# A change to a kernel

A Trainium2 kernel in Tile for eight cores. Each change is traced through the code before it is run; then its result is given, and at the end why.

## The inputs

From the reference program:

~~~python
kernel_name = 'mk_cond_seq_d1_seqx_r4_8a4a62'
~~~

The reference program's inputs, by name, type and shape, before any split over the cores:

~~~text
x: bfloat16 [16, 256, 256]
cond_1024: bfloat16 [16, 256]
L0_cond_adaln_mamba_w: bfloat16 [256, 768]
L0_cond_adaln_mamba_b: bfloat16 [768]
L0_cond_adaln_mlp_w: bfloat16 [256, 768]
L0_cond_adaln_mlp_b: bfloat16 [768]
L0_cond_mlp_w1: bfloat16 [256, 512]
L0_cond_mlp_w2: bfloat16 [256, 512]
L0_cond_mlp_w3: bfloat16 [512, 256]
L0_cond_fwd_in_w: bfloat16 [256, 1024]
L0_cond_fwd_xproj_w: bfloat16 [512, 640]
L0_cond_fwd_dt_bias: bfloat16 [512]
L0_cond_fwd_A_log: bfloat16 [512, 64]
L0_cond_fwd_D: bfloat16 [512]
L0_cond_fwd_out_w: bfloat16 [512, 256]
L0_cond_bwd_in_w: bfloat16 [256, 1024]
L0_cond_bwd_xproj_w: bfloat16 [512, 640]
L0_cond_bwd_dt_bias: bfloat16 [512]
L0_cond_bwd_A_log: bfloat16 [512, 64]
L0_cond_bwd_D: bfloat16 [512]
L0_cond_bwd_out_w: bfloat16 [512, 256]
~~~

## The kernel

This version passes the check below.

~~~python
from concourse import mybir
BF = mybir.dt.bfloat16
F32 = mybir.dt.float32
ALU = mybir.AluOpType
ACTF = mybir.ActivationFunctionType
ENG = mybir.EngineType
EPS = 1e-5
PRE = "L0_cond_"
DIRS = ("fwd", "bwd")
T = 512
L = 256
TC = 8
def input_shard_spec():
    ax = ("core_a", "core_b", "hbm")
    return {"x": (ax, None, None), "cond_1024": (ax, None)}
def kernel(tc, ins, outs):
    nc = tc.nc
    W = {k[len(PRE):]: v[:] for k, v in ins.items() if k.startswith(PRE)}
    x, cond, out = ins["x"][:], ins["cond_1024"][:], outs[0][:]
    with tc.sbuf_pool(name="const", bufs=1) as cp:
        IJ = cp.tile([128, 3, 128], BF, name="IJ")
        M16 = cp.tile([128, 16], BF, name="M16")
        maskq = cp.tile([128, 4], F32, name="maskq")
        M64 = cp.tile([128, 64], BF, name="M64")
        ones = cp.tile([1, 128], BF, name="ones")
        nc.gpsimd.memset(IJ[:], 0.0)
        def diag(ap, n, base, step):
            nc.gpsimd.affine_select(out=ap, in_=ap, pattern=[[step, n]], compare_op=ALU.not_equal, fill=1.0, base=base, channel_multiplier=1)
        diag(IJ[:, 0, :], 128, 0, -1)
        diag(IJ[:, 1, 0:64], 64, -63, 1)
        diag(IJ[:, 1, 64:128], 64, -127, 1)
        diag(IJ[:, 2, 64:128], 64, 0, -1)
        diag(IJ[:, 2, 0:64], 64, -64, -1)
        m16f = cp.tile([128, 16], F32, name="m16f")
        nc.vector.tensor_reduce(out=m16f[:], in_=IJ[:, 0, :].rearrange("p (l j) -> p j l", j=16), axis=mybir.AxisListType.X, op=ALU.add)
        nc.vector.tensor_copy(out=M16[:], in_=m16f[:])
        nc.vector.tensor_tensor(out=M64[:], in0=IJ[:, 0, 0:64], in1=IJ[:, 0, 64:128], op=ALU.add)
        nc.vector.tensor_reduce(out=maskq[:], in_=M64[:].rearrange("p (q e) -> p q e", q=4), axis=mybir.AxisListType.X, op=ALU.add)
        nc.gpsimd.memset(ones[:], 1.0)
        mhalf = cp.tile([128, 4], F32, name="mhalf")
        nc.gpsimd.memset(mhalf[:], -0.5)
        xt = cp.tile([128, 4, 256], BF, name="xt")
        ow, dD = {}, {}
        dtY = {}
        xs, sz, dtX, Ut, Ax, dcb, yg, CT, bc = {}, {}, {}, {}, {}, {}, {}, {}, {}
        for d in DIRS:
            xs[d] = cp.tile([128, 4, T], BF, name=f"xs_{d}")
            sz[d] = cp.tile([128, 4, T], BF, name=f"sz_{d}")
            dtX[d] = cp.tile([128, 8, 64], BF, name=f"dtX_{d}")
            dtY[d] = cp.tile([128, 8, L], BF, name=f"dtY_{d}")
            Ut[d] = cp.tile([128, 4, 512], BF, name=f"Ut_{d}")
            Ax[d] = cp.tile([128, 4, 8, 64], BF, name=f"Ax_{d}")
            CT[d] = cp.tile([128, L], BF, name=f"CT_{d}")
            bc[d] = cp.tile([128, 4, 128], BF, name=f"bc_{d}")
            ow[d] = cp.tile([128, 4, 256], BF, name=f"ow_{d}")
        diags = cp.tile([128, 4, 512], BF, name="diags")
        for f, d in enumerate(DIRS):
            dcb[d] = diags[:, f].rearrange("p (k t) -> p k t", k=4)
            dD[d] = diags[:, 2 + f].rearrange("p (k t) -> p k t", k=4)
        ysb = cp.tile([128, 8, 512], BF, name="ysb")
        Psel = cp.tile([128, 2, 2, 128], BF, name="Psel")
        g1 = cp.tile([128, 256], F32, name="g1")
        g2 = cp.tile([128, 256], F32, name="g2")
        m2 = cp.tile([128, 4, 2], F32, name="m2")
        CH = [TC] * 31 + [7]
        CT0 = [1 + sum(CH[:c]) for c in range(len(CH))]
        CHUNK = [0] + [c for c, n in enumerate(CH) for _ in range(n)]
        GN = [8 // n for n in CH]
        NB = [16 // g for g in GN]
        END = [sum(NB[:c + 1]) for c in range(len(CH))]
        ORDER = [(c, f, g0) for c in range(len(CH)) for f in range(2) for g0 in range(0, 8, GN[c])]
        Bx, E, A, Y, H, TMP, Cx = {}, {}, {}, {}, {}, {}, {}
        with (
            tc.sbuf_pool(name="early", bufs=1) as ep,
            tc.psum_pool(name="psA", bufs=3) as psA,
            tc.manual_schedule(engines={ENG.PE, ENG.DVE, ENG.Activation, ENG.Pool}),
        ):
            emitted = 0
            def make_B(d, tb, h, lo, hi, eng):
                if lo == 0:
                    Bx[d, tb, h] = ep.tile([128, 32, 64], BF, name=f"Bx_{d}", bufs=2)
                n = hi - lo
                eng.tensor_tensor(out=Bx[d, tb, h][:, lo:hi], in0=bc[d][:, tb, 0:64].unsqueeze(1).to_broadcast([128, n, 64]), in1=M64[:, 32 * h + lo:32 * h + hi].unsqueeze(2).to_broadcast([128, n, 64]), op=ALU.mult)
            def put_C(d, tb, h):
                view = Cx[d, h][:].rearrange("p (t s) -> p t s", s=65)[:, :, 32 * DIRS.index(d)]
                t0 = tb * 64 + h * 32
                nc.gpsimd.tensor_copy(out=view, in_=CT[d][:, t0:t0 + 32])
            def make_E(d, c, eng, lo=0, hi=8):
                if lo == 0:
                    E[d, c] = ep.tile([128, 8, TC, 16], BF, name=f"E_{d}", bufs=2)
                n, t0, w = CH[c], CT0[c], hi - lo
                eng.tensor_tensor(out=E[d, c][:, lo:hi, 0:n], in0=(dtX if t0 + n <= 64 else dtY)[d][:, lo:hi, t0:t0 + n].unsqueeze(3).to_broadcast([128, w, n, 16]), in1=M16[:].unsqueeze(1).unsqueeze(1).to_broadcast([128, w, n, 16]), op=ALU.mult)
            def bank(get=None):
                nonlocal emitted
                if emitted >= len(ORDER):
                    return
                c, f, g0 = ORDER[emitted]
                emitted += 1
                d, n = DIRS[f], CH[c]
                G = GN[c]
                if g0 == 0:
                    A[d, c] = ep.tile([128, TC, 512], BF, name=f"A_{d}", bufs=3)
                ag = get() if get else psA.tile([128, 512], F32, name="arg")
                for g in range(G):
                    for q in range(4):
                        for b in range(2):
                            R = slice((1 - b) * 64, (2 - b) * 64)
                            o = ag[b * 64:b * 64 + 64, g * 64 * n:(g + 1) * 64 * n].rearrange("p (t q e) -> p q t e", q=4, e=16)[:, q]
                            nc.tensor.matmul(o, lhsT=Ax[d][R, q, g0 + g, :], rhs=E[d, c][R, g0 + g, 0:n, :], start=True, stop=True)
                o = A[d, c][:, 0:n].rearrange("p t (g j e) -> p g j t e", g=4, j=2)[:, g0 % 4:g0 % 4 + G, g0 // 4]
                nc.scalar.activation(out=o, in_=ag[:, 0:G * n * 64].rearrange("p (g t e) -> p g t e", g=G, t=n), func=ACTF.Exp, scale=-1.0)
                if g0 + G == 8 and c + 2 < len(CH):
                    make_E(d, c + 2, nc.gpsimd)
            cb, zps = {}, {}
            adw, inx, inz, xpw, alog, dtb, Dk, adT, adr, hT, hTs, dtbf, dtb4 = {}, {}, {}, {}, {}, {}, {}, {}, {}, {}, {}, {}, {}
            for s in ("mamba", "mlp"):
                adw[s] = ep.tile([128, 2, 768], BF, name=f"adw_{s}")
                adT[s] = ep.tile([128, 4], BF, name=f"adT_{s}")
                adr[s] = ep.tile([1, 256], BF, name=f"adr_{s}")
            for d in DIRS:
                inz[d] = ep.tile([128, 4, 4, 64], BF, name=f"inz_{d}")
                hTs[d] = ep.tile([128, 2, T], BF, name=f"hTs_{d}")
                xpw[d] = ep.tile([128, 4, 640], BF, name=f"xpw_{d}")
                hT[d] = ep.tile([128, 2, 4, 2, 64], BF, name=f"hT_{d}")
                cb[d] = ep.tile([128, 4], F32, name=f"cb_{d}")
                Dk[d] = ep.tile([128, 4], BF, name=f"Dk_{d}")
            cT = ep.tile([128, 2, 2], BF, name="cT")
            cB = ep.tile([128, 2, 2, 64], BF, name="cB")
            dt = {"fwd": ysb[:, 4:8], "bwd": diags[:]}
            u = {d: ep.tile([128, 4, T], BF, name=f"u_{d}") for d in DIRS}
            def modvec(ps, s, m):
                for c in range(4):
                    o = ps[:, 2 * c:2 * c + 2]
                    for k in range(2):
                        nc.tensor.matmul(o, lhsT=adw[s][:, k, c * 128:(c + 1) * 128], rhs=cT[:, k, :], start=(k == 0), stop=(k == 1))
                pv = ps[:, 0:8].rearrange("p (c b) -> p c b", c=4)
                nc.vector.tensor_tensor(out=m[:], in0=pv, in1=adT[s][:].unsqueeze(2).to_broadcast([128, 4, 2]), op=ALU.add)
                nc.vector.tensor_scalar(out=m[:, 2:4, :], in0=m[:, 2:4, :], scalar1=1.0, scalar2=None, op0=ALU.add)
            def gate(s, g):
                ps = psA.tile([128, 512], F32, name="arg")
                for k in range(2):
                    nc.tensor.matmul(ps[:, :256], lhsT=cB[:, k].rearrange("p b i -> p (b i)"), rhs=adw[s][:, k, 512:768], start=(k == 0), stop=False)
                nc.tensor.matmul(ps[:, :256], lhsT=ones[:], rhs=adr[s][:], start=False, stop=True)
                nc.scalar.activation(out=g[:], in_=ps[:, :256], func=ACTF.Copy)
            def zpart(d, m, k4):
                k = k4 // 2
                if k4 == 0:
                    zps[d, m] = psA.tile([128, 512], F32, name="arg")
                ps = zps[d, m]
                for h in range(2):
                    q = slice(h * 64, h * 64 + 64)
                    src = hT[d][q, k].rearrange("p a b t -> p (a b t)") if k4 % 2 == h else hTs[d][q, k]
                    nc.tensor.matmul(ps[(1 - h) * 64:(2 - h) * 64, :], lhsT=inz[d][q, k4, m, :], rhs=src, start=(k4 == 0), stop=(k4 == 3))
                if k4 == 3:
                    nc.scalar.activation(out=sz[d][:, m, :], in_=ps[:], func=ACTF.Copy)
            def c_state(ps, d, lo, hi):
                for tb in range(lo, hi):
                    for b in range(2):
                        nc.tensor.matmul(ps[b * 64:(b + 1) * 64, tb * 64:(tb + 1) * 64], lhsT=bc[d][b * 64:(b + 1) * 64, tb, 64:128], rhs=IJ[b * 64:(b + 1) * 64, 0, b * 64:(b + 1) * 64], start=True, stop=True)
                nc.vector.tensor_copy(out=CT[d][:, lo * 64:hi * 64], in_=ps[:, lo * 64:hi * 64])
            with (
                tc.sbuf_pool(name="pre", bufs=1) as pp,
                tc.psum_pool(name="psP", bufs=5) as ps0,
            ):
                def misc():
                    return ps0.tile([128, 512], F32, name="misc")
                def load(eng, dst, src):
                    eng.dma_start(out=dst, in_=src)
                def kp(w):
                    return w.rearrange("(k p) n -> p k n", p=128)
                c2 = pp.tile([2, 256], BF, name="c2")
                for d in DIRS:
                    inx[d] = pp.tile([128, 2, 512], BF, name=f"inx_{d}")
                    alog[d] = pp.tile([128, 4, 64], BF, name=f"alog_{d}")
                    dtb4[d] = pp.tile([128, 128], BF, name=f"dtb4_{d}")
                    nc.gpsimd.memset(dtb4[d][:], 0.0)
                    dtb[d] = pp.tile([128, 4], BF, name=f"dtb_{d}")
                load(nc.sync, xt[0:64], x[0].rearrange("(k p) d -> p k d", p=64))
                load(nc.scalar, c2[:], cond)
                load(nc.scalar, xt[64:128], x[1].rearrange("(k p) d -> p k d", p=64))
                load(nc.sync, adw["mamba"][:], kp(W["adaln_mamba_w"]))
                load(nc.scalar, adT["mamba"][:], W["adaln_mamba_b"][0:512].rearrange("(k p) -> p k", p=128))
                for d in DIRS:
                    load(nc.sync, alog[d][:], kp(W[f"{d}_A_log"]))
                for d in DIRS:
                    load(nc.sync, inx[d][:], kp(W[f"{d}_in_w"][:, 0:512]))
                for d in DIRS:
                    load(nc.scalar, dtb[d][:], W[f"{d}_dt_bias"].rearrange("(k p) -> p k", p=128))
                for d in DIRS:
                    load(nc.sync, xpw[d][:], kp(W[f"{d}_xproj_w"]))
                for d in DIRS:
                    load(nc.sync, dtb4[d][0:4], W[f"{d}_dt_bias"].rearrange("(k p) -> k p", p=128))
                load(nc.sync, adw["mlp"][:], kp(W["adaln_mlp_w"]))
                for s in ("mamba", "mlp"):
                    load(nc.sync, adr[s][:], W[f"adaln_{s}_b"][512:768].unsqueeze(0))
                load(nc.sync, adT["mlp"][:], W["adaln_mlp_b"][0:512].rearrange("(k p) -> p k", p=128))
                for d in DIRS:
                    load(nc.sync, Dk[d][:], W[f"{d}_D"].rearrange("(k p) -> p k", p=128))
                for d in DIRS:
                    load(nc.sync, ow[d][:], kp(W[f"{d}_out_w"]))
                wz = ysb[:, 0, :]
                nc.vector.memset(wz, 0.0)
                def warm(n, cols=512):
                    ps = misc()
                    for _ in range(n):
                        nc.tensor.matmul(ps[:, 0:cols], lhsT=wz[:, 0:128], rhs=wz[:, 0:cols], start=True, stop=True)
                warm(8)
                S = pp.tile([128, 2, 2, 128], BF, name="S")
                nc.gpsimd.memset(S[:], 0.0)
                for b in range(2):
                    nc.gpsimd.tensor_copy(out=S[:, :, b, (1 - b) * 64:(2 - b) * 64], in_=IJ[:, 0].rearrange("p (j r) -> p j r", j=2))
                sel4 = pp.tile([128, 4, 128], BF, name="sel4")
                nc.gpsimd.tensor_copy(out=sel4[:], in_=IJ[:, 0, 0:4].unsqueeze(2).to_broadcast([128, 4, 128]))
                st = pp.tile([128, 4, 6], F32, name="st")
                mv = pp.tile([128, 4, 2], F32, name="mv")
                rs = pp.tile([128, 4], F32, name="rs")
                xn = pp.tile([128, 4, 256], BF, name="xn")
                ps = misc()
                for k in range(2):
                    nc.tensor.matmul(ps[:, 2 * k:2 * k + 2], lhsT=c2[:, k * 128:(k + 1) * 128], rhs=IJ[0:2, 2, 64:66], start=True, stop=True)
                for k in range(4):
                    nc.vector.bn_stats(out=st[:, k, :], in_=xt[:, k, :])
                for k in range(4):
                    nc.vector.bn_aggr(out=mv[:, k, :], in_=st[:, k, :])
                nc.vector.tensor_scalar(out=rs[:], in0=mv[:, :, 1], scalar1=EPS, scalar2=None, op0=ALU.add)
                nc.gpsimd.tensor_tensor(out=rs[:], in0=rs[:], in1=mhalf[:], op=ALU.pow)
                nc.vector.tensor_copy(out=cT[:], in_=ps[:, 0:4].rearrange("p (k b) -> p k b", k=2))
                for d in DIRS:
                    dtbf[d] = pp.tile([128, 4], F32, name=f"dtbf_{d}")
                    nc.vector.tensor_copy(out=dtbf[d][:], in_=dtb[d][:])
                m1 = pp.tile([128, 4, 2], F32, name="m1")
                for k in range(4):
                    nc.vector.tensor_scalar(out=xn[:, k, :], in0=xt[:, k, :], scalar1=mv[:, k, 0:1], scalar2=rs[:, k:k + 1], op0=ALU.subtract, op1=ALU.mult)
                warm(10)
                modvec(misc(), "mamba", m1)
                Ae = {d: pp.tile([128, 4, 64], BF, name=f"Ae_{d}") for d in DIRS}
                for d in DIRS:
                    nc.scalar.activation(out=Ae[d][:], in_=alog[d][:], func=ACTF.Exp)
                nc.scalar.preload_act_table(ACTF.Silu)
                raw = {}
                for d in DIRS:
                    ps = misc()
                    for jj in range(2):
                        for b in range(2):
                            nc.tensor.matmul(ps[:, jj * 256:(jj + 1) * 256], lhsT=S[:, jj, b, :], rhs=Ae[d][:].rearrange("p g s -> p (g s)"), start=(b == 0), stop=(b == 1))
                    raw[d] = ps
                warm(3)
                for f, d in enumerate(DIRS):
                    for dm in range(2):
                        ps = misc()
                        for tb in range(4):
                            o = (tb, 3 - tb)[f]
                            nc.tensor.matmul(ps[:, o * 128:(o + 1) * 128], lhsT=xn[:, tb, dm * 128:(dm + 1) * 128], rhs=IJ[:, f, :], start=True, stop=True)
                        for bp in range(2):
                            o = hT[d][:, dm, :, bp, :]
                            i_ = ps[:].rearrange("p (k b i) -> p k b i", k=4, b=2)[:, :, bp, :]
                            if bp == 0:
                                nc.vector.tensor_scalar(out=o, in0=i_, scalar1=m1[:, 2 + dm, bp:bp + 1], scalar2=m1[:, dm, bp:bp + 1], op0=ALU.mult, op1=ALU.add)
                            else:
                                nc.scalar.activation(out=o, in_=i_, func=ACTF.Identity, scale=m1[:, 2 + dm, bp:bp + 1], bias=m1[:, dm, bp:bp + 1])
                warm(3)
                def inproj(d, m):
                    ps = misc()
                    for k in range(2):
                        nc.tensor.matmul(ps[:], lhsT=inx[d][:, k, m * 128:(m + 1) * 128], rhs=hT[d][:, k].rearrange("p a b t -> p (a b t)"), start=(k == 0), stop=(k == 1))
                    nc.scalar.activation(out=xs[d][:, m, :], in_=ps[:], func=ACTF.Silu)
                for d in DIRS:
                    ps, raw[d] = raw[d], pp.tile([128, 512], BF, name=f"raw_{d}")
                    nc.vector.tensor_copy(out=raw[d][:], in_=ps[:])
                    for q in range(4):
                        nc.vector.tensor_scalar(out=Ax[d][:, q].rearrange("p g s -> p (g s)"), in0=raw[d][:], scalar1=maskq[:, q:q + 1], scalar2=None, op0=ALU.mult)
                for d in DIRS:
                    for m in range(4):
                        inproj(d, m)
                for d in DIRS:
                    for h in range(2):
                        nc.sync.dma_start(out=hTs[d][h * 64:(h + 1) * 64], in_=hT[d][(1 - h) * 64:(2 - h) * 64].rearrange("p k a b t -> p k (a b t)"))
                for d in DIRS:
                    for h in range(2):
                        Cx[d, h] = ep.tile([128, 32 * 65], BF, name=f"Cx_{d}{h}")
                        nc.gpsimd.memset(Cx[d, h][:], 0.0)
                def xproj(d, o, m, lo, hi, first=True):
                    for k in range(4):
                        nc.tensor.matmul(o, lhsT=xpw[d][:, k, m * 128:(m + 1) * 128], rhs=xs[d][:, k, lo:hi], start=(first and k == 0), stop=(k == 3 and (first or m == 3)))
                def bc_tok(d, lo, hi, ps=None):
                    ps = ps or misc()
                    for tb in range(lo, hi):
                        for k in range(4):
                            nc.tensor.matmul(ps[:, tb * 128:(tb + 1) * 128], lhsT=xs[d][:, k, tb * 128:(tb + 1) * 128], rhs=xpw[d][:, k, 512:640], start=(k == 0), stop=(k == 3))
                    nc.vector.tensor_copy(out=bc[d][:, lo:hi].rearrange("p a b -> p (a b)"), in_=ps[:, lo * 128:hi * 128])
                def permute0(d):
                    ps = misc()
                    for g in range(8):
                        tok = dt[d][:, g % 4, 0:128].rearrange("p (b i) -> p b i", b=2)
                        for b in range(2):
                            nc.tensor.matmul(ps[:, g * 64:(g + 1) * 64], lhsT=S[:, g // 4, b, :], rhs=tok[:, b, :], start=(b == 0), stop=(b == 1))
                    nc.vector.tensor_copy(out=dtX[d][:], in_=ps[:].rearrange("p (g t) -> p g t", g=8))
                for d in DIRS:
                    ps = misc()
                    nc.tensor.matmul(ps[:], lhsT=dtb4[d][:], rhs=sel4[:].rearrange("p a b -> p (a b)"), start=True, stop=False)
                    for m in range(4):
                        xproj(d, ps[:, m * 128:(m + 1) * 128], m, 0, 128, first=False)
                    nc.scalar.activation(out=dt[d][:, :, 0:128], in_=ps[:].rearrange("p (m t) -> p m t", m=4), func=ACTF.Softplus)
                nc.scalar.preload_act_table(ACTF.Exp)
                def xrest(ps, d, m, on_act):
                    xproj(d, ps[:, 0:384], m, 128, 512)
                    o = dt[d][:, m, 128:512]
                    if on_act:
                        nc.scalar.activation(out=o, in_=ps[:, 0:384], func=ACTF.Identity, bias=dtbf[d][:, m:m + 1])
                    else:
                        nc.vector.tensor_scalar(out=o, in0=ps[:, 0:384], scalar1=dtbf[d][:, m:m + 1], scalar2=None, op0=ALU.add)
                permute0("fwd")
                make_E("fwd", 0, nc.vector, 0, 2)
                make_E("fwd", 0, nc.vector, 2, 8)
                for d in DIRS:
                    bc_tok(d, 0, 1)
                permute0("bwd")
                for m in range(4):
                    xrest(misc(), "fwd", m, False)
                make_E("bwd", 0, nc.gpsimd)
                for d in DIRS:
                    make_E(d, 1, nc.gpsimd)
                for d in DIRS:
                    make_B(d, 0, 0, 0, 8, nc.gpsimd)
                for d in DIRS:
                    nc.vector.tensor_tensor(out=u[d][:, :, 0:128], in0=dt[d][:, :, 0:128], in1=xs[d][:, :, 0:128], op=ALU.mult)
                    for m in range(4):
                        nc.sync.dma_start_transpose(out=Ut[d][:, 0, m * 128:(m + 1) * 128], in_=u[d][:, m, 0:128])
                def bc_rest(ps, d):
                    bc_tok(d, 1, 4, ps)
                def first_pool(ps):
                    for d in DIRS:
                        put_C(d, 0, 0)
                        make_B(d, 0, 0, 8, 32, nc.gpsimd)
                side = {4: [(xrest, ("bwd", 0, False)), (bc_rest, ("fwd",)), (bc_rest, ("bwd",)), (xrest, ("bwd", 1, False))],
                        9: [(c_state, ("fwd", 0, 4)), (c_state, ("bwd", 0, 4)), (first_pool, ()), (xrest, ("bwd", 2, False)), (xrest, ("bwd", 3, False))]}
                for n in range(END[0]):
                    bank(misc if n in (0, 1, 5, 6, 10) else None)
                    for fn, args in side.get(n, []):
                        fn(*((None,) if fn is first_pool else (misc(),)), *args)
            with (
                tc.sbuf_pool(name="scan", bufs=1, reuse_waits="tile") as sp,
                tc.psum_pool(name="psS", bufs=2, reuse_waits="tile") as ps1,
            ):
                def outer(d, t):
                    H[d, t] = ps1.tile([128, 512], F32, name=f"H_{d}")
                    tb, tt = divmod(t, 64)
                    h, i = divmod(tt, 32)
                    for b in range(2):
                        q = slice(b * 64, b * 64 + 64)
                        nc.tensor.matmul(H[d, t][b * 64:b * 64 + 64, :], lhsT=Bx[d, tb, h][q, i, :], rhs=Ut[d][q, tb, :], start=True, stop=(t == 0))
                def cterm(t, f):
                    d = DIRS[f]
                    tb, tt = divmod(t, 64)
                    h, i = divmod(tt, 32)
                    j = t // 32
                    if j not in Y:
                        Y[j] = ps1.tile([128, 512], F32, name="Y", bufs=1)
                    for b in range(2):
                        q = slice(b * 64, b * 64 + 64)
                        nc.tensor.matmul(Y[j][(1 - b) * 64:(2 - b) * 64, :], lhsT=Cx[d, h][q, i * 64:(i + 1) * 64], rhs=TMP[d, t][q, :], start=(f == 0 and (t == 1 or i == 0)), stop=(f == 1 and i == 31))
                    if i == 31:
                        if f == 1:
                            nc.scalar.activation(out=ysb[:, j, :], in_=Y[j][:], func=ACTF.Copy)
                        if tb + 1 < 4:
                            make_B(d, tb + 1, h, 0, 32, nc.gpsimd)
                            put_C(d, tb + 1, h)
                for t in (1, 0):
                    for d in DIRS:
                        outer(d, t)
                pend = [(t, f) for t in range(1, L) for f in range(2)]
                hold = 0
                pe = act = 0.0
                def can_c(n):
                    return hold == 0 and pend and 2 * pend[0][0] + pend[0][1] <= n
                def next_c():
                    nonlocal hold, pe, act
                    ct, f = pend.pop(0)
                    cterm(ct, f)
                    pe += 0.26
                    if ct % 32 == 31 and f == 1:
                        act += 0.478
                        hold = 3
                def can_a(t):
                    return emitted < len(ORDER) and ORDER[emitted][0] <= CHUNK[t - 1] + 2
                def next_a():
                    nonlocal pe, act
                    bank()
                    pe += 0.26
                    act += 0.478
                def unit(t, f, goal, own):
                    nonlocal hold, pe, act
                    n = 2 * t + f
                    pe = max(0.0, pe - 0.602)
                    act = max(0.0, act - 0.602)
                    hold = max(0, hold - 1)
                    late = goal + 12 - emitted
                    def lag():
                        return n - 2 * pend[0][0] - pend[0][1] if can_c(n) else -1
                    if act <= 0.6 and can_a(t):
                        next_a()
                    own()
                    if act < 0.5 and late > 0 and lag() < 3 and pe < 0.4 and can_a(t):
                        next_a()
                    if lag() >= 0 and (pe < 0.55 or lag() >= 6):
                        next_c()
                    if lag() >= 0 and (pe < 0.66 or lag() >= 8):
                        next_c()
                    if zq and t > 40 and lag() < 1 and pe < (0.53 if late <= 0 else 0.27):
                        zpart(*zq[0])
                        pe += 0.26
                        act += 0.478 * (zq[0][2] == 3)
                        zq.pop(0)
                    elif emitted == len(ORDER) and not zq and ends and pe < 0.5:
                        fn, args = ends.pop(0)
                        fn(*args)
                        pe += 0.53
                def late_pool():
                    for d in DIRS:
                        put_C(d, 0, 1)
                        make_B(d, 0, 1, 0, 32, nc.gpsimd)
                def late_misc():
                    nc.gpsimd.memset(Psel[:], 0.0)
                    for f in range(2):
                        for h in range(2):
                            nc.gpsimd.tensor_copy(out=Psel[:, f, h].rearrange("p (b h i) -> p b h i", b=2, h=2)[:, :, h], in_=IJ[:, 2].rearrange("p (b h i) -> p b h i", b=2, h=2)[:, :, f])
                    nc.gpsimd.tensor_copy(out=cB[:], in_=cT[:].unsqueeze(3).to_broadcast([128, 2, 2, 64]))
                    for d in DIRS:
                        prod = sp.tile([128, 4, 64], F32, name=f"prod_{d}")
                        nc.gpsimd.tensor_tensor(out=prod[:], in0=bc[d][:, :, 0:64], in1=bc[d][:, :, 64:128], op=ALU.mult)
                        w = 32
                        while w:
                            o = prod[:, :, 0:w] if w > 1 else cb[d][:].unsqueeze(2)
                            nc.gpsimd.tensor_tensor(out=o, in0=prod[:, :, 0:w], in1=prod[:, :, w:2 * w], op=ALU.add)
                            w //= 2
                        nc.gpsimd.tensor_tensor(out=dcb[d][:], in0=IJ[:, 0:1, :].to_broadcast([128, 4, 128]), in1=cb[d][:].unsqueeze(2).to_broadcast([128, 4, 128]), op=ALU.mult)
                        nc.gpsimd.tensor_tensor(out=dD[d][:], in0=IJ[:, 0:1, :].to_broadcast([128, 4, 128]), in1=Dk[d][:].unsqueeze(2).to_broadcast([128, 4, 128]), op=ALU.mult)
                def modvec2():
                    modvec(psA.tile([128, 512], F32, name="arg"), "mlp", m2)
                zq = [(d, m, k4) for m in range(4) for d in DIRS for k4 in range(4)]
                ends = [(gate, ("mamba", g1)), (modvec2, ()), (gate, ("mlp", g2))]
                gated = False
                for t in range(1, L):
                    if t == 10:
                        late_pool()
                    if t == 20:
                        for e in DIRS:
                            nc.scalar.activation(out=dt[e][:, :, 128:512], in_=dt[e][:, :, 128:512], func=ACTF.Softplus)
                        nc.scalar.preload_act_table(ACTF.Exp)
                        act += 5.2
                        for e in DIRS:
                            for jj in range(2):
                                for b in range(2):
                                    src = dt[e][jj * 64:jj * 64 + 64].rearrange("p g (k b i) -> p (g k) b i", b=2, i=64)[:, :, b, :]
                                    dst = dtY[e][(1 - b) * 64:(2 - b) * 64, jj * 4:jj * 4 + 4, :].rearrange("p g (k i) -> p (g k) i", i=64)
                                    nc.sync.dma_start(out=dst, in_=src)
                        for e in DIRS:
                            for k4 in range(4):
                                for h in range(2):
                                    src = W[f"{e}_in_w"][k4 * 64:(k4 + 1) * 64, 512:1024].rearrange("r (m h e) -> r m h e", m=4, h=2)[:, :, 1 - h]
                                    nc.sync.dma_start(out=inz[e][h * 64:(h + 1) * 64, k4], in_=src)
                    if t == 26:
                        for e in DIRS:
                            nc.gpsimd.tensor_tensor(out=u[e][:, :, 128:512], in0=dt[e][:, :, 128:512], in1=xs[e][:, :, 128:512], op=ALU.mult)
                            for m in range(4):
                                nc.sync.dma_start_transpose(out=Ut[e][:, 1:4, m * 128:(m + 1) * 128], in_=u[e][:, m, 128:512])
                    if t == 100:
                        late_misc()
                    while emitted < END[CHUNK[t]]:
                        bank()
                    for f, d in enumerate(DIRS):
                        tmp = TMP[d, t] = sp.tile([128, 512], BF, name=f"tmp_{d}", bufs=6)
                        c = CHUNK[t]
                        i = t - CT0[c]
                        nc.vector.tensor_tensor(out=tmp[:], in0=H[d, t - 1][:], in1=A[d, c][:, i, :], op=ALU.mult)
                        if t + 1 < L:
                            for b in range(2):
                                q = slice(b * 64, b * 64 + 64)
                                nc.tensor.matmul(H[d, t][q, :], lhsT=IJ[q, 0, b * 64:b * 64 + 64], rhs=tmp[q, :], start=False, stop=True)
                        goal = END[c] + (NB[c + 1] * (2 * i + f + 1) // (2 * CH[c]) if c + 1 < len(CH) else 0)
                        unit(t, f, goal, (lambda: outer(d, t + 1)) if t + 2 < L else lambda: None)
                        if emitted == len(ORDER) and not zq and not gated:
                            gated = True
                            for e in DIRS:
                                nc.scalar.activation(out=sz[e][:], in_=sz[e][:], func=ACTF.Silu)
                while pend:
                    next_c()
                for args in zq:
                    zpart(*args)
                if not gated:
                    for e in DIRS:
                        nc.scalar.activation(out=sz[e][:], in_=sz[e][:], func=ACTF.Silu)
                for fn, args in ends:
                    fn(*args)
        with (
            tc.sbuf_pool(name="tail", bufs=1, reuse_waits="tile") as tp,
            tc.psum_pool(name="psT", bufs=8, reuse_waits="tile") as ps2,
        ):
            def tmisc():
                return ps2.tile([128, 512], F32, name="tmisc")
            w1 = tp.tile([128, 2, 512], BF, name="w1")
            w2 = tp.tile([128, 2, 512], BF, name="w2")
            w3 = tp.tile([128, 4, 256], BF, name="w3")
            nc.sync.dma_start(out=w1[:], in_=W["mlp_w1"].rearrange("(k p) n -> p k n", p=128))
            nc.sync.dma_start(out=w2[:], in_=W["mlp_w2"].rearrange("(k p) n -> p k n", p=128))
            nc.sync.dma_start(out=w3[:], in_=W["mlp_w3"].rearrange("(k p) n -> p k n", p=128))
            for d in DIRS:
                yg[d] = tp.tile([128, 4, T], BF, name=f"yg_{d}")
            ob = tp.tile([128, 4, 256], BF, name="ob")
            x1 = tp.tile([128, 4, 256], F32, name="x1")
            x1g = tp.tile([128, 4, 256], F32, name="x1g")
            xn2 = tp.tile([128, 4, 256], BF, name="xn2")
            h2 = tp.tile([128, 2, 4, 128], BF, name="h2")
            gT = tp.tile([128, 4, 4, 128], BF, name="gT")
            ft = tp.tile([128, 4, 256], F32, name="ft")
            KS = (1, 2, 0, 3)
            fins = [tp.tile([128, 256], BF, name=f"fin{n}") for n in range(4)]
            everys = [tp.tile([128, 8, 256], BF, name=f"every{n}") for n in range(4)]
            def mixer(k):
                for f, d in ((1, "bwd"), (0, "fwd")):
                    tb = (k, 3 - k)[f]
                    ps = tmisc()
                    for dg in range(4):
                        o = ps[:, dg * 128:(dg + 1) * 128]
                        nc.tensor.matmul(o, lhsT=dD[d][:, dg, :], rhs=xs[d][:, dg, tb * 128:(tb + 1) * 128], start=True, stop=False)
                        nc.tensor.matmul(o, lhsT=Ut[d][:, tb, dg * 128:(dg + 1) * 128], rhs=dcb[d][:, tb, :], start=False, stop=False)
                        for h in range(2):
                            nc.tensor.matmul(o, lhsT=ysb[:, 2 * tb + h, dg * 128:(dg + 1) * 128], rhs=Psel[:, f, h, :], start=False, stop=(h == 1))
                    s = slice(tb * 128, (tb + 1) * 128)
                    nc.vector.tensor_tensor(out=yg[d][:, :, s], in0=ps[:].rearrange("p (g t) -> p g t", g=4), in1=sz[d][:, :, s], op=ALU.mult)
            def outproj(k):
                tb = 3 - k
                ps = tmisc()
                for dg in range(4):
                    nc.tensor.matmul(ps[:, :256], lhsT=yg["bwd"][:, dg, tb * 128:(tb + 1) * 128], rhs=ow["bwd"][:, dg, :], start=(dg == 0), stop=(dg == 3))
                nc.scalar.activation(out=ob[:, tb, :], in_=ps[:, :256], func=ACTF.Copy)
                ps = tmisc()
                for dg in range(4):
                    nc.tensor.matmul(ps[:, :256], lhsT=yg["fwd"][:, dg, k * 128:(k + 1) * 128], rhs=ow["fwd"][:, dg, :], start=(dg == 0), stop=False)
                nc.tensor.matmul(ps[:, :256], lhsT=IJ[:, 1, :], rhs=ob[:, tb, :], start=False, stop=True)
                nc.vector.tensor_tensor(out=x1g[:, k, :], in0=ps[:, :256], in1=g1[:], op=ALU.mult)
                nc.gpsimd.tensor_tensor(out=x1[:, k, :], in0=x1g[:, k, :], in1=xt[:, k, :], op=ALU.add)
            def norm(ks):
                st = tp.tile([128, 2, 6], F32, name="st2", bufs=2)
                mv = tp.tile([128, 2, 2], F32, name="mv2", bufs=2)
                rs = tp.tile([128, 2, 2], F32, name="rs2", bufs=2)
                for j, k in enumerate(ks):
                    nc.vector.bn_stats(out=st[:, j, :], in_=x1[:, k, :])
                    nc.vector.bn_aggr(out=mv[:, j, :], in_=st[:, j, :])
                nc.vector.tensor_scalar(out=rs[:, :, 0], in0=mv[:, :, 1], scalar1=EPS, scalar2=None, op0=ALU.add)
                nc.gpsimd.tensor_tensor(out=rs[:, :, 0], in0=rs[:, :, 0], in1=mhalf[:, 0:2], op=ALU.pow)
                nc.vector.scalar_tensor_tensor(out=rs[:, :, 1], in0=mv[:, :, 0], scalar=-1.0, in1=rs[:, :, 0], op0=ALU.mult, op1=ALU.mult)
                for j, k in enumerate(ks):
                    nc.scalar.activation(out=xn2[:, k, :], in_=x1[:, k, :], func=ACTF.Identity, scale=rs[:, j, 0:1], bias=rs[:, j, 1:2])
            def modulate(ks):
                for dm in range(2):
                    ps = tmisc()
                    for j, k in enumerate(ks):
                        nc.tensor.matmul(ps[:, j * 128:(j + 1) * 128], lhsT=xn2[:, k, dm * 128:(dm + 1) * 128], rhs=IJ[:, 0, :], start=True, stop=True)
                    n = KS.index(ks[0])
                    for bp in range(2):
                        s = slice(bp * 64, bp * 64 + 64)
                        o, i_ = h2[:, dm, n:n + 2, s], ps[:, 0:256].rearrange("p (k t) -> p k t", k=2)[:, :, s]
                        if bp == 0:
                            nc.vector.tensor_scalar(out=o, in0=i_, scalar1=m2[:, 2 + dm, 0:1], scalar2=m2[:, dm, 0:1], op0=ALU.mult, op1=ALU.add)
                        else:
                            nc.scalar.activation(out=o, in_=i_, func=ACTF.Identity, scale=m2[:, 2 + dm, 1:2], bias=m2[:, dm, 1:2])
            def mlp(n):
                for m in range(4):
                    ps = tmisc()
                    for w, o in ((w1, ps[:, 0:256]), (w2, ps[:, 256:512])):
                        for k in range(2):
                            nc.tensor.matmul(o, lhsT=w[:, k, m * 128:(m + 1) * 128], rhs=h2[:, k, n:n + 2].rearrange("p a b -> p (a b)"), start=(k == 0), stop=(k == 1))
                    sg1 = tp.tile([128, 256], BF, name="sg1", bufs=4)
                    nc.scalar.activation(out=sg1[:], in_=ps[:, 0:256], func=ACTF.Silu)
                    nc.vector.tensor_tensor(out=gT[:, m, n:n + 2].rearrange("p a b -> p (a b)"), in0=ps[:, 256:512], in1=sg1[:], op=ALU.mult)
            def final(n):
                ps = tmisc()
                for m in range(4):
                    nc.tensor.matmul(ps[:, :256], lhsT=gT[:, m, n, :], rhs=w3[:, m, :], start=(m == 0), stop=(m == 3))
                nc.vector.tensor_tensor(out=ft[:, n, :], in0=ps[:, :256], in1=g2[:], op=ALU.mult)
                eng = nc.vector if n == 3 else nc.gpsimd
                eng.tensor_tensor(out=fins[n][:], in0=ft[:, n, :], in1=x1[:, KS[n], :], op=ALU.add)
            mixer(1)
            mixer(2)
            outproj(1)
            outproj(2)
            mixer(0)
            norm((1, 2))
            mixer(3)
            modulate((1, 2))
            outproj(0)
            outproj(3)
            mlp(0)
            norm((0, 3))
            final(0)
            final(1)
            modulate((0, 3))
            mlp(2)
            final(2)
            final(3)
            orow = out.rearrange("(r two) (k p) d -> two k p r d", two=2, p=64)
            with tc.collective(replica_groups=[list(range(8))], shared_outs=[e[:] for e in everys], sems=4) as cc:
                sems = list(cc.sems)
                for n in range(4):
                    cc.remote_dma_broadcast_einops(everys[n][:], fins[n][:], remote_sem=sems[n], repeat="R p f -> S p R f")
                for n in range(4):
                    cc.wait_inc(sems[n], 16, acquire=[everys[n][:]])
            for n, k in enumerate(KS):
                for bp in range(2):
                    eng = (nc.sync, nc.scalar)[bp]
                    eng.dma_start(out=orow[bp, k], in_=everys[n][bp * 64:bp * 64 + 64, :, :])
~~~

## The check

Each version is built for the chip and then run in the instruction-level simulator with its race detector on. The run must end, and the outputs must be finite and agree with the reference within bounds. A version can fail by a data race, a semaphore race, a deadlock, NaN or inf, wrong values, a read of memory that it has not written, or a refusal by the build. The simulator fills memory that was never written with NaN and refuses most reads of bytes that still belong to an earlier tile. Tile gives a tile its slot at its first write; tiles of one tag take their slots in the order in which the code first writes them, while other ready work may be reordered; a deadlock over slots is found when the kernel is built. The race detector takes semaphore waits and drains, with what follows from them, as order. Queue order serves between TensorE's matmuls and transposes, except in the row-tile case below; on another engine it does not order a compute instruction's write after an earlier compute instruction's read, whatever the distance. It also counts as data races, when nothing orders them, two engines on one PSUM bank and 32-partition quadrant, reads included; two matmuls from different row tiles of one tiling mode into one bank and quadrant; and two Pool instructions in which different Q7 cores both read or both write the same 16 partitions, the cores being counted from each operand's start partition. A wait on an engine's compute instruction covers its earlier compute instructions. Most reads of SBUF or PSUM bytes last written under another tensor's name are refused, padding included.

## Change 1, to the kernel above

~~~diff
--- before.py
+++ after.py
@@ -176,8 +176,8 @@
                     nc.gpsimd.memset(dtb4[d][:], 0.0)
                     dtb[d] = pp.tile([128, 4], BF, name=f"dtb_{d}")
                 load(nc.sync, xt[0:64], x[0].rearrange("(k p) d -> p k d", p=64))
-                load(nc.scalar, c2[:], cond)
                 load(nc.scalar, xt[64:128], x[1].rearrange("(k p) d -> p k d", p=64))
+                load(nc.sync, c2[:], cond)
                 load(nc.sync, adw["mamba"][:], kp(W["adaln_mamba_w"]))
                 load(nc.scalar, adT["mamba"][:], W["adaln_mamba_b"][0:512].rearrange("(k p) -> p k", p=128))
                 for d in DIRS:
@@ -225,9 +225,6 @@
                 nc.vector.tensor_scalar(out=rs[:], in0=mv[:, :, 1], scalar1=EPS, scalar2=None, op0=ALU.add)
                 nc.gpsimd.tensor_tensor(out=rs[:], in0=rs[:], in1=mhalf[:], op=ALU.pow)
                 nc.vector.tensor_copy(out=cT[:], in_=ps[:, 0:4].rearrange("p (k b) -> p k b", k=2))
-                for d in DIRS:
-                    dtbf[d] = pp.tile([128, 4], F32, name=f"dtbf_{d}")
-                    nc.vector.tensor_copy(out=dtbf[d][:], in_=dtb[d][:])
                 m1 = pp.tile([128, 4, 2], F32, name="m1")
                 for k in range(4):
                     nc.vector.tensor_scalar(out=xn[:, k, :], in0=xt[:, k, :], scalar1=mv[:, k, 0:1], scalar2=rs[:, k:k + 1], op0=ALU.subtract, op1=ALU.mult)
@@ -265,6 +262,9 @@
                         nc.tensor.matmul(ps[:], lhsT=inx[d][:, k, m * 128:(m + 1) * 128], rhs=hT[d][:, k].rearrange("p a b t -> p (a b t)"), start=(k == 0), stop=(k == 1))
                     nc.scalar.activation(out=xs[d][:, m, :], in_=ps[:], func=ACTF.Silu)
                 for d in DIRS:
+                    dtbf[d] = pp.tile([128, 4], F32, name=f"dtbf_{d}")
+                    nc.vector.tensor_copy(out=dtbf[d][:], in_=dtb[d][:])
+                for d in DIRS:
                     ps, raw[d] = raw[d], pp.tile([128, 512], BF, name=f"raw_{d}")
                     nc.vector.tensor_copy(out=raw[d][:], in_=ps[:])
                     for q in range(4):
@@ -312,9 +312,13 @@
                 permute0("fwd")
                 make_E("fwd", 0, nc.vector, 0, 2)
                 make_E("fwd", 0, nc.vector, 2, 8)
+                permute0("bwd")
+                for d in DIRS:
+                    u0 = pp.tile([128, 4, 128], BF, name=f"u0_{d}")
+                    nc.vector.tensor_tensor(out=u0[:], in0=dt[d][:, :, 0:128], in1=xs[d][:, :, 0:128], op=ALU.mult)
+                    nc.sync.dma_start_transpose(out=Ut[d][:, 0, :].rearrange("p (m c) -> p m c", m=4), in_=u0[:].rearrange("p m t -> p (m t)"))
                 for d in DIRS:
                     bc_tok(d, 0, 1)
-                permute0("bwd")
                 for m in range(4):
                     xrest(misc(), "fwd", m, False)
                 make_E("bwd", 0, nc.gpsimd)
@@ -322,10 +326,6 @@
                     make_E(d, 1, nc.gpsimd)
                 for d in DIRS:
                     make_B(d, 0, 0, 0, 8, nc.gpsimd)
-                for d in DIRS:
-                    nc.vector.tensor_tensor(out=u[d][:, :, 0:128], in0=dt[d][:, :, 0:128], in1=xs[d][:, :, 0:128], op=ALU.mult)
-                    for m in range(4):
-                        nc.sync.dma_start_transpose(out=Ut[d][:, 0, m * 128:(m + 1) * 128], in_=u[d][:, m, 0:128])
                 def bc_rest(ps, d):
                     bc_tok(d, 1, 4, ps)
                 def first_pool(ps):
~~~

### Trace

1. The diff, in order.
 - Load of `c2` ([2,256] BF) moves from `nc.scalar` to `nc.sync`, after both `xt` loads are written.
 - `dtbf_{d}` ([128,4] F32, pool `pre`) and its vector copies move from before `m1` to just before the `raw` copies.
 - `permute0("bwd")` moves ahead of the two `bc_tok(d, 0, 1)` calls. The order of `misc` tags (`psP`, bufs=5) changes.
 - New tiles `u0_fwd` and `u0_bwd` ([128,4,128] BF, pool `pre`) take the first product. One transpose per direction writes `Ut[d][:, 0]`.
 - The old products into `u[d][:, :, 0:128]` and eight transposes are removed.

2. `c2`. Its one writer is the sync load; its reader is `lhsT=c2[:, k * 128:(k + 1) * 128]`. The name and tile are unchanged, and Tile tracks the read after write through the DMA semaphore. It closes there.

3. `dtbf`. Is any read moved before its write? The readers are `dtbf[d][:, m:m + 1]` and `bias=dtbf[d][...]` inside `xrest`, first called as `xrest(misc(), "fwd", m, False)`. That comes after `permute0`, later than the new copy. `dtb[d]` was loaded long before. Closed.

4. `permute0("bwd")` reads `dt["bwd"][:, g % 4, 0:128]`, written by the Softplus loop over both directions earlier, and `S`. It writes `dtX["bwd"]`, first read by `make_E("bwd", 0, nc.gpsimd)` later. Its `misc` tile is evacuated by the vector copy inside the same function, and each `bc_tok` tile by its own copy. No tile is held across the swap, so five slots cannot cycle on it. Closed.

5. Transposed layout. Is `Ut[p, 0, m*128+c]` still `u[c, m, p]`? Input `u0` viewed as `p (m t)` is [128,512]; its column m·128+t goes to `out[t, m, c]` in [128,4,128]. For m=0, t=5, c=7: input partition 7, column 5, lands at partition 5, `Ut` column 7. For m=3, t=127, c=0: column 511 lands at partition 127, column 384. The t == 26 call uses the same shape rule with [128,384] to [128,3,128]. Dtype is BF, partitions a multiple of 16, destination SBUF, issued from sync (HWDGE), as the Trainium skill's DMA page asks. All transposes come from `nc.sync`, so there is one stream. Layout closes.

6. Are `u[d]` columns 0:128 read anywhere now? The remaining uses are `u[e][:, :, 128:512]` and `u[e][:, m, 128:512]`, both from column 128. No unwritten read.

7. Space. `u` stays whole, so `u0` is pure growth of 2×4·128·2 = 2048 bytes. Per partition, with 32-byte padding:
 - `const`: IJ 768, small tiles and ones 544, xt 2048; per direction 5·4096 + 1024 + 1024 + 512 + 2048 = 25088, twice 50176; diags 4096, ysb 8192, Psel 1024, g1 and g2 2048, m2 32. Sum 68928.
 - `early`: Bx 16384, E 8192, A 8·512·2·3·2 = 49152, adw 6144, adT and adr 1088, inz 4096, hTs 4096, xpw 10240, hT 4096, cb and Dk 128, cT and cB 544, u 8192, Cx 4·4160 = 16640. Sum 128992.
 - `pre` before: c2 512, inx 4096, alog 1024, dtb4 512, dtb 64, S 1024, sel4 1024, st 96, mv and rs 64, xn 2048, dtbf 64, m1 32, Ae 1024, raw 2048. Sum 13632.
 Before: 68928 + 128992 + 13632 = 211552. The Trainium skill's SBUF page gives 224 KiB less 16 KiB, 208 KiB = 212992, so 1440 were free. The later `scan` pool, 12·1024 + 2·1024 = 14336, makes 212256, which also fits.

8. After: `pre` is 15680 and the total 213600, above 212992 by 608 bytes. Could padding account for it? The small tiles hold under 400 bytes of padding in all, so the unpadded total still exceeds the limit. Could the two `u0` tiles share a slot? Their names differ, `u0_fwd` and `u0_bwd`, as `raw_{d}` and `inx_{d}` do; so they take two slots. All three pools are open together at that point. The suspicion stands.

9. Weighing: data flow and layout hold. The space total is exceeded regardless of schedule, before any run. The remaining doubt is that the page calls the usable size approximate. The forecast is a refusal by the build for lack of SBUF space in `pre`.

Verdict before the run: the build refuses it (chance of passing: 17 in 100).

### Result

The version was refused by the build.

~~~text
ValueError: Not enough space for pool "pre" with 15.3125 kb per partition, max_allocated=0 in MemoryType.SB. There was 14.5625 kb per partition left
Pool allocated at kernel.py:182
~~~

## Trying a fix

Step 8 found it: the 15.3125 kb of `pre` is its 15680 bytes. The message leaves 14.5625 kb, or 14912, so 768 are missing, not 608. `u0_fwd` and `u0_bwd` add 2048; `raw[d]`, equally large and idle after `Ax`, can hold each product.

~~~diff
--- before.py
+++ after.py
@@ -315,7 +315,6 @@
                 permute0("bwd")
                 for d in DIRS:
-                    u0 = pp.tile([128, 4, 128], BF, name=f"u0_{d}")
-                    nc.vector.tensor_tensor(out=u0[:], in0=dt[d][:, :, 0:128], in1=xs[d][:, :, 0:128], op=ALU.mult)
-                    nc.sync.dma_start_transpose(out=Ut[d][:, 0, :].rearrange("p (m c) -> p m c", m=4), in_=u0[:].rearrange("p m t -> p (m t)"))
+                    nc.vector.tensor_tensor(out=raw[d][:].rearrange("p (m t) -> p m t", m=4), in0=dt[d][:, :, 0:128], in1=xs[d][:, :, 0:128], op=ALU.mult)
+                    nc.sync.dma_start_transpose(out=Ut[d][:, 0, :].rearrange("p (m c) -> p m c", m=4), in_=raw[d][:])
                 for d in DIRS:
                     bc_tok(d, 0, 1)
~~~

`pre` falls back to 13632 bytes, 1280 below the 14912 left, and the one transpose per direction stays. The new write to `raw[d]` follows the four reads into `Ax`, a dependency that Tile tracks, and no later line reads the old values. The remaining risk is a fault that the space refusal hid, chiefly in the [128,512] transpose into [128,4,128] or the new order of `misc` tiles. Both look sound, so a pass is likely. Chance of passing: 88 in 100.

The patched version passed the check.

The run confirms that the patched version builds and passes, so the [128,512] transpose and the new `misc` order hold together; no hunk was tested alone, and it was not run on a chip. The patch cures the shortage for the check and keeps one transpose per direction. It gives up only the separate `u0` tiles. `u[d][:, 0, :]`, idle until `t == 26`, would be another place by the code, though no run shown tried it.

## Why change 1 failed

The rule that decides is the message's: a pool must fit in what the open pools leave. `const`, `early` and `pre` are open together, so no schedule alters the sum, and the tile shapes supply it. Before the change the printed tiles of `pre` came to 13632 bytes, 1280 below what was left, and that margin protected these lines. The first product then lay in `u`, which `early` holds in any case.

On a chip. The build refuses this version, so no program exists and nothing reaches a chip.

The trace in hindsight. The forecast was right. Step 8 decided it, on step 7's sum for `pre`.

Two numbers are false against the message. Step 7: "so 1440 were free"; 14912 less 13632 gives 1280. Step 8: "above 212992 by 608 bytes"; the excess is 15680 − 14912 = 768. Both are off by 160 bytes because `const` and `early` were counted as 197920 against a limit of 212992, leaving 15072. The printed tiles recount to 197920, so the source of the 160 is not shown.

The result settles the doubt in step 9 over the approximate size, and confirms that the two `u0` names do not share a slot. The pass of the patched version bears out steps 2 to 6 for the lines it keeps.

To carry over. When a change adds tiles to a pool opened beside others in a nearly full SBUF, add up every open pool in bytes, counting each distinct name as its own slot where no `tag=` is given (tiles of one tag share slots), times its `bufs`, and treat the SBUF page's approximate limit as uncertain by a few hundred bytes.
